# A change to a kernel

A Trainium2 kernel in raw Bass. Each change is traced through the code before it is run; then its result is given, and at the end why.

## The inputs

From the reference program:

~~~python
kernel_name = 'mk_gnn_resnorm_d1_gnn_r32_4e9b6c'
_drawn_inputs = setup_inputs
def setup_inputs(seed: int=0):
    np.random.seed(seed)
    _w = jnp.asarray
    def _rec_inputs():
        import jax
        import jax.numpy as jnp
        _gk = jax.random.key(seed)
        x = -0.000202 + 1 * jax.random.normal(jax.random.fold_in(_gk, 1), (3125, 128), jnp.float32)
        _s = jax.random.randint(jax.random.fold_in(_gk, 2), (25000,), 0, 3125, jnp.int32)
        _d = jax.random.randint(jax.random.fold_in(_gk, 3), (25000,), 0, 3125, jnp.int32)
        _loop = jnp.arange(3125, dtype=jnp.int32)
        src = jnp.concatenate([_s, _d, _loop])
        dst = jnp.concatenate([_d, _s, _loop])
        _o = jnp.argsort(dst, stable=True)
        src = src[_o]
        dst = dst[_o]
        edge_attr_128 = -8.513e-05 + 0.999844 * jax.random.normal(jax.random.fold_in(_gk, 12), (53125, 128), jnp.float32)
        return (x, src, dst, edge_attr_128)
    x, src, dst, edge_attr_128 = _rec_inputs()
    def _L0_gnn_setup():
        import jax, jax.numpy as jnp
        import numpy as np
        N_NODES = 50000
        N_EDGES = 20000
        EMB = 128
        BN_EPS = 1e-05
        key = jax.random.key(seed)
        ks = jax.random.split(key, 8)
        node_feat = jax.random.normal(ks[0], (N_NODES, EMB), dtype=jnp.float32)
        edge_feat = jax.random.normal(ks[1], (N_EDGES, EMB), dtype=jnp.float32)
        src = jax.random.randint(ks[2], (N_EDGES,), 0, N_NODES, dtype=jnp.int64)
        dst = jax.random.randint(ks[3], (N_EDGES,), 0, N_NODES, dtype=jnp.int64)
        eps = jnp.zeros((1,), dtype=jnp.float32)
        W1 = jax.random.normal(ks[4], (EMB, 2 * EMB), dtype=jnp.float32) * (1.0 / np.sqrt(EMB))
        b1 = jnp.zeros((2 * EMB,), dtype=jnp.float32)
        gamma = jnp.ones((2 * EMB,), dtype=jnp.float32)
        beta = jnp.zeros((2 * EMB,), dtype=jnp.float32)
        W2 = jax.random.normal(ks[5], (2 * EMB, EMB), dtype=jnp.float32) * (1.0 / np.sqrt(2 * EMB))
        b2 = jnp.zeros((EMB,), dtype=jnp.float32)
        return {'node_feat': node_feat, 'edge_feat': edge_feat, 'src': src, 'dst': dst, 'eps': eps, 'W1': W1, 'b1': b1, 'gamma': gamma, 'beta': beta, 'W2': W2, 'b2': b2}
    _L0_gnn_all = _L0_gnn_setup()
    _L0_gnn_in = {k: v for k, v in _L0_gnn_all.items() if k in ('eps', 'W1', 'b1', 'gamma', 'beta', 'W2', 'b2')}
    del _L0_gnn_all
    return {'x': x, 'src': src, 'dst': dst, 'edge_attr_128': edge_attr_128, 'L0_gnn_eps': _L0_gnn_in['eps'], 'L0_gnn_W1': _L0_gnn_in['W1'], 'L0_gnn_b1': _L0_gnn_in['b1'], 'L0_gnn_gamma': _L0_gnn_in['gamma'], 'L0_gnn_beta': _L0_gnn_in['beta'], 'L0_gnn_W2': _L0_gnn_in['W2'], 'L0_gnn_b2': _L0_gnn_in['b2']}
def setup_inputs(seed=0):
    import zlib
    import numpy as np
    out = dict(_drawn_inputs(seed))
    spreads = {'L0_gnn_b1': (0.0, 0.1),
     'L0_gnn_gamma': (1.0, 0.2),
     'L0_gnn_beta': (0.0, 0.1),
     'L0_gnn_b2': (0.0, 0.1)}
    factors = {}
    for name, (base, spread) in spreads.items():
        noise = np.random.default_rng([zlib.crc32(name.encode()), seed]).standard_normal(out[name].shape)
        drawn = base * np.exp(spread * noise) if base else spread * noise
        out[name] = jnp.asarray(drawn.astype(out[name].dtype))
    for name, factor in factors.items():
        out[name] = (out[name] * factor).astype(out[name].dtype)
    return out
~~~

## The kernel

This version passes the check below. Parts that the changes do not touch are left out, as marked.

~~~python
import itertools
from contextlib import ExitStack
import numpy as np
import concourse.bass as bass
from concourse import mybir
ALU = mybir.AluOpType
ACT = mybir.ActivationFunctionType
AX_X = mybir.AxisListType.X
F32 = mybir.dt.float32
F16 = mybir.dt.float16
BF16 = mybir.dt.bfloat16
I32 = mybir.dt.int32
P = 128
BANK = 512
LN_EPS = 1e-5
BN_EPS = 1e-5
ROWS = 2
GROUP = P * ROWS
WIN = 20
WIN_A = 12
FROM_B = 5
WIN_B = 15
GROUPS_C = 158
BLOCKS_C = (12, 12, 17, 25, 30, 30, 22, 10)
CHUNK = 2
CHUNKS = 4
SLOTS = 7
BATCH = 4
BATCHES = 3
CARRY = 8
RING_K = 8
AHEAD = 4
BANKS_C = 3
ACC = 3
SUMS = 5
BANKS_S = 3
LAG = 2
SETTLE = 2
MARGIN = 30
SPARE = 72
LOADS = 16
PAD = 8192
PARTS = 3
FIRST = 17
SLOTS_W = (2, 6, 10, 14, 18)
SUMMED = (0, 1, 2, 3)
SPLITS_W = (19, 22, 26)
RESTS_W = (8, 11, 14, 17)
ROWS_W = (4, 7, 10, 13, 16, 20)
COLUMNS_W = (4, 22, 26, 50, 56, 62)
SCALES_W = (7, 31, 35, 58, 64, 70)
STAGES_G = (16, 48, 96)
STAGES_W = (6, 33, 54)
W_LISTS = 4
W_CLAMP = 2
W_TESTS = 72
PORT = 14
BATCHES_G = 2
KEEP = 0
KEEP_FROM = 0
ROUNDS = 16
SUM = 670
COUNT = 750
KEPT = 0
HITS = 2280
HITS_W = 16
GAP = 6
GATHER_FIRST = 20000
ACT_FROM = 5
FILL_HEAD = 14
FILLS = ((6, 2), (9, 1))
LOAD_0 = 16
def lay_out(inputs):
    x, src, dst, edge = (np.asarray(inputs[name]) for name in ("x", "src", "dst", "edge_attr_128"))
    n, d = x.shape
    e = src.shape[0]
    nt, g = -(-n // P), -(-e // GROUP)
    def listed(v):
        return np.pad(v, (0, g * GROUP - e), mode="edge").reshape(g, ROWS, P).transpose(2, 0, 1).reshape(P, g * ROWS)
    def spread(v):
        return np.broadcast_to(v, (P, v.shape[0]))
    heads = np.concatenate([listed(dst)[:, :ROWS * FIRST], listed(src)[:, :ROWS * FIRST], spread(dst[::GROUP][:FIRST])], axis=1)
    rows = np.pad(x, ((0, nt * P - n), (0, 0))).reshape(nt, P, d).transpose(1, 0, 2).reshape(P, nt * d)
    edges = np.pad(edge, ((0, g * GROUP - e), (0, 0))).reshape(g, ROWS, P, d).transpose(2, 0, 1, 3).reshape(P, g * ROWS * d)
    laid = {"x": x, "x_columns": x.T, "x_rows": rows, "src_lists": listed(src), "dst_lists": listed(dst),
            "dst_firsts": dst[::GROUP], "head_lists": heads, "edge_lists": edges}
    for name in ("L0_gnn_eps", "L0_gnn_W1", "L0_gnn_b1", "L0_gnn_gamma", "L0_gnn_beta", "L0_gnn_W2", "L0_gnn_b2"):
        laid[name] = np.asarray(inputs[name])
    return {name: np.ascontiguousarray(v) for name, v in laid.items()}
def gnn_layer(nc, E, x, xt, xp, src, dst, starts, heads, edge, eps, w1, b1, gamma, beta, w2, b2, out):
    N, D = x.shape
    H = w1.shape[1]
    HH = H // P
    NT = -(-N // P)
    NL = N - (NT - 1) * P
    NB = -(-N // BANK)
    G = -(-E // GROUP)
    GL = E - (G - 1) * GROUP
    T = G * ROWS
    GC = GROUPS_C
    NG = G - GC
    F = len(BLOCKS_C)
    ENDS = [sum(BLOCKS_C[:f + 1]) for f in range(F)]
    def nominal(g):
        return g * GROUP * N // E
    STARTS = [0] + [2 * ((nominal(g) - MARGIN) // 2) for g in ENDS[:-1]]
    CNT = 2 * -(-(nominal(GC - 1) + 1 + MARGIN + WIN) // 2)
    SIZES = [hi - lo for lo, hi in zip(STARTS, STARTS[1:] + [CNT])]
    KEYS_A = NT * WIN_A
    KEYS_B = NT * WIN_B
    KEYS_E = KEYS_B + KEYS_B % 2
    KEYS = NT * WIN
    UNITS = NT * PARTS
    def spans(c_at):
        return [c_at[g - 1] + SETTLE for g in ENDS[:-1]] + [G]
    def share(ready, w):
        for f in range(F - 1):
            if ready[f] <= w < ready[f + 1]:
                n, i = ready[f + 1] - ready[f], w - ready[f]
                return f, UNITS * i // n, UNITS * (i + 1) // n
        return 0, 0, 0
    def arrange():
        order = [(w + 1) * NG // G > w * NG // G for w in range(G)]
        total = 0
        for _ in range(ROUNDS):
            ready = spans([w for w in range(G) if not order[w]])
            step = (total - GATHER_FIRST) / (NG - 1)
            old, now, m, n, order = order, 0, 0, 0, []
            for w in range(G):
                if total:
                    gathered = n < NG - 1 and (m == GC or now >= GATHER_FIRST + n * step) or w == G - 1
                else:
                    gathered = old[w]
                f, u0, u1 = share(ready, w)
                own = SUM if gathered else SUM + COUNT + KEPT * (KEEP_FROM <= m < KEEP)
                now += max(own, HITS * (w < HITS_W)) + (u1 - u0) * (SIZES[f] + GAP)
                order.append(gathered)
                m, n = m + (not gathered), n + gathered
            total = now
        return order
    IN_WINDOW = arrange()
    C_AT = [w for w in range(G) if not IN_WINDOW[w]]
    G_AT = [w for w in range(G) if IN_WINDOW[w]]
    C_OF = {w: m for m, w in enumerate(C_AT)}
    G_OF = {w: n for n, w in enumerate(G_AT)}
    READY = spans(C_AT)
    def units(w):
        return share(READY, w)
    ROW_PIECES = [(t, t + 4) for t in range(0, NT - 5, 4)] + [(NT - 5, NT - 3), (NT - 3, NT - 1), (NT - 1, NT)]
    EARLY = STARTS[-1] // BANK
    KB = -(-GC // CARRY)
    assert D == P and H == HH * P and 0 < GL and GC % 2 == 0 and ENDS[-1] == GC and BANK == 4 * P
    assert KEYS <= BANK and max(SIZES) <= BANK and C_AT[0] == 0 and G_AT[-1] == G - 1 and GC % CHUNK == 0
    assert NG > SLOTS and 4 * (NB - 1) + 1 == NT
    def width(b):
        return min(BANK, N - b * BANK)
    def rows_of(t):
        return NL if t == NT - 1 else P
    out_v = out.rearrange("p (t d) -> p t d", d=D)
    with ExitStack() as ctx:
        def sb(name, shape, dt=F32):
            return ctx.enter_context(nc.sbuf_tensor(name, shape, dt))
        def sem(name):
            return ctx.enter_context(nc.semaphore(name))
        big = sb("big", [P, NT * CNT // 2])
        at = [0]
        def part(n):
            v = big[:, at[0]:at[0] + n]
            at[0] += n
            assert at[0] <= NT * CNT // 2
            return v
        cnt = big[:, :].bitcast(F16).rearrange("p (t n) -> p t n", t=NT)
        hT = part(HH * N).rearrange("p (h n) -> p h n", h=HH)
        oN = part(NT * D).rearrange("p (t d) -> p t d", d=D)
        hit_all = part(NB * BANK).rearrange("p (b n) -> p b n", b=NB)
        msg = part(ROWS * D).rearrange("p (j d) -> p j d", d=D)
        grow = part(ROWS * D).rearrange("p (j d) -> p j d", d=D)
        iota_n = part(BANK)
        zeros = part(P)
        dcol = part(T)
        rl = part(2 * BANK).rearrange("p (a n) -> p a n", a=2)
        bst = part(HH * NB * 6).rearrange("p (h b s) -> p h b s", h=HH, b=NB)
        lst = part(NT * 6).rearrange("p (t s) -> p t s", s=6)
        lag = part(NT * 2).rearrange("p (t s) -> p t s", s=2)
        lsd, lrs, lnb = (part(NT) for _ in range(3))
        bag = part(HH * 2).rearrange("p (h s) -> p h s", s=2)
        sd, rsd, scl, ms, sft = (part(HH) for _ in range(5))
        def corner(i, n):
            end = ((NT - i) * CNT - SPARE) // 2
            return big[:, end - n:end]
        LAP = E // N
        LAPS = -(-G // LAP)
        assert E == N * LAP and GROUP % LAP * (LAP - 1) < LAP
        dst_l = corner(0, T).bitcast(I32)
        src_l = corner(1, GC * ROWS).bitcast(I32)
        hi = corner(2, GC * ROWS).bitcast(I32)
        starts_l = corner(3, G).bitcast(I32)
        heads_l = corner(11, (2 * ROWS + 1) * FIRST).bitcast(I32)
        dst_h, src_h = (heads_l[:, i * ROWS * FIRST:(i + 1) * ROWS * FIRST] for i in range(2))
        starts_h = heads_l[:, 2 * ROWS * FIRST:]
        same = corner(4, GC)
        gap = corner(5, G - 1)
        past = corner(6, GC)
        least_first, most_first = (corner(i, LAPS * LAP)[0:1, :].bitcast(I32) for i in (7, 8))
        strays = corner(9, G)[0:1, :]
        minus = corner(10, P // 2).bitcast(BF16)
        CORNER = next(m for m in range(GC) if nominal(m) + MARGIN + WIN > CNT - SPARE - 2 * (T + 1))
        xN = sb("xN", [P, NT, D])
        xr = sb("xr", [P, NT, D])
        x3_room = sb("x3_room", [P, NT * D // 2])
        x3 = x3_room[:, :].bitcast(BF16).rearrange("p (t d) -> p t d", d=D)
        aggT = sb("aggT", [P, N + WIN])
        w1_sb = sb("w1_sb", [P, H])
        w2_sb = sb("w2_sb", [P, HH, D])
        col = sb("col", [P, 3, HH])
        ones = sb("ones", [P, P])
        ident = sb("ident", [P, P])
        iota_w = sb("iota_w", [P, ROWS, WIN_B])
        iota_k = sb("iota_k", [P, KEYS_A], F16)
        iota_b = sb("iota_b", [P, KEYS_E], F16)
        iota_c = sb("iota_c", [P, CARRY, NT], F16)
        pads = sb("pads", [P, ROWS])
        b2_l = sb("b2_l", [P, D])
        eps_1 = sb("eps_1", [P, 2])
# ... lines 225 to 229 left out
        TESTS = 10
# ... lines 231 to 239 left out
        ebuf = sb("ebuf", [P, CHUNKS, CHUNK, ROWS * D])
        egat = sb("egat", [P, SLOTS, ROWS * D])
        hit_c = sb("hit_c", [P, BATCHES, BATCH * ROWS, WIN_B])
        hit_g = sb("hit_g", [P, BATCHES_G, BATCH * ROWS, WIN_B])
        hit_k = sb("hit_k", [P, RING_K, KEYS_A + KEYS_E], F16)
        hit_l = sb("hit_l", [P, RING_K, ROWS, P], F16)
        hit_n = sb("hit_n", [P, 2, CARRY, NT], F16)
        tick = sb("tick", [P, 2])
        epsc = sb("epsc", [P, 2])
        warm = sb("warm", [1, 1])
        ps = ctx.enter_context(nc.psum_tensor("ps", [P, 8, BANK], F32))
        def sum_of(w):
            at = w % 2 * BANK // 2
            return ps[:, SUMS + w // 2 % BANKS_S, at:at + WIN]
# ... lines 254 to 339 left out
        rows_written = sem("rows_written")
        slot_gathered = [sem(f"slot_gathered{k}") for k in range(SLOTS)]
        chunk_loaded = [sem(f"chunk_loaded{a}") for a in range(CHUNKS)]
        slot_loaded = [sem(f"slot_loaded{k}") for k in range(SLOTS)]
        def upper(v):
            return v.bitcast(BF16).rearrange("p t (d two) -> p t d two", two=2)[:, :, :, 1]
        block = ctx.enter_context(nc.Block())
        edge_g = edge.rearrange("p (g c) -> p g c", c=ROWS * D)
        def pieces(b):
            return 4 * b, min(4 * b + 4, NT)
        def columns_of(g):
            return max(0, nominal(g) - MARGIN) // BANK, min(N - 1, nominal(g) + MARGIN + WIN) // BANK
        early_g = columns_of(GC)[0]
        T_ORDER = [0] + [b for i in range(NB) for b in (early_g + i, 1 + i) if (b < NB if b >= early_g else b == 1 + i)]
        T_ORDER = list(dict.fromkeys(T_ORDER))
        X_AT = list(ROWS_W)
        T_AT = list(COLUMNS_W)
        SCALE_AT = list(SCALES_W)
        SLOT_AT = list(SLOTS_W)
        CHUNK_AT = [CHUNK * c - (5 if c < 12 else 6 if c == 12 else 7) for c in range(3, GC // CHUNK)]
        W_WEIGHTS = 40
        assert len(SLOT_AT) == SLOTS - 2 and len(set(CHUNK_AT)) == len(CHUNK_AT)
        SUM_B = list(SUMMED)
        SPLIT_B = [b for b in range(NB) if b not in SUM_B]
        SPLIT_AT = list(SPLITS_W)
        REST_AT = list(RESTS_W)
        LAST_AT = [w + 2 for w in REST_AT]
        def store_of(w):
            return next(m for m in range(GC) if C_AT[m] >= w)
        assert len(SPLIT_AT) == len(SPLIT_B) and len(REST_AT) == len(SUM_B) and G % 2 == 0 and LAG == 2 and len(T_AT) == len(SCALE_AT) == len(X_AT) == NB - 1 and CHUNKS == 4
        STAGES = list(STAGES_G) + [GC]
        def stage_of(g):
            return next(k for k, end in enumerate(STAGES) if g < end)
        assert all(width(b) == BANK for b in SUM_B) and LAST_AT[-1] < READY[1]
        def load_from(g):
            return 0 if g < LOAD_0 else max(LOAD_0, g - g % LOADS)
        def load_to(g):
            return LOAD_0 if g < LOAD_0 else min(g - g % LOADS + LOADS, GC)
        assert G_AT[0] > 1 and W_CLAMP < min(G_AT[0], C_AT[LOADS]) + LAG
        def light(w):
            return w in G_OF or C_OF[w] % BATCH == BATCH - 1
        def lights(w, n):
            return list(itertools.islice((v for v in range(w, G) if light(v)), n))
        PLACES_AT, CARRY_AT, KEYS_AT = zip(*(lights(w, 3) for w in STAGES_W))
        TEST_AT = lights(W_TESTS, 15)[::2]
        ADD_AT = [next(w for w in range(READY[f] + 1, G) if light(w)) for f in range(1, F - 1)] + [G + 1]
        W_LAST = W_TESTS - 2
        assert FIRST == STAGES[0] + 1 and STAGES[0] == LOADS == LOAD_0
        assert W_LISTS + 1 < G_AT[0]
        TEST_F = next(f for f in range(1, F) if READY[f] + 8 > TEST_AT[-1])
        W_WORST = READY[TEST_F] + 8
        W_SHARED = W_WORST + 4
        assert TEST_AT[-1] < W_WORST and W_SHARED + 2 < READY[TEST_F + 1]
        assert TEST_AT[-1] + LAG < C_AT[CORNER] and W_LISTS < PLACES_AT[0] and KEYS_AT[-1] < W_TESTS
        @block.sync
        def _(sp):
            sp.dma_start(heads_l, heads).then_inc(heads_loaded, 16)
            def rows_piece(b):
                t0, t1 = pieces(b)
                sp.dma_start(xN[:, t0:t1, :], xp[:, t0 * D:t1 * D].rearrange("p (t d) -> p t d", d=D)).then_inc(x_loaded[b], 16)
            def columns_piece(b):
                v = slice(b * BANK, b * BANK + width(b))
                sp.dma_start(aggT[:, v], xt[:, v]).then_inc(columns_loaded[b], 16)
            def chunk(c):
                sp.dma_start(ebuf[:, c % CHUNKS, :, :],
                             edge_g[:, c * CHUNK:(c + 1) * CHUNK, :]).then_inc(chunk_loaded[c % CHUNKS], 16)
            def slot(n):
                sp.dma_start(egat[:, n % SLOTS, :], edge_g[:, GC + n, :]).then_inc(slot_loaded[n % SLOTS], 16)
            chunk(0)
            slot(0)
# ... lines 410 to 418 left out
            for w in range(G):
# ... lines 420 to 428 left out
                if w in G_OF:
                    if G_OF[w] + SLOTS < NG:
                        sp.wait_ge(window_summed, w + 1)
                        slot(G_OF[w] + SLOTS)
                elif C_OF[w] in CHUNK_AT:
                    sp.wait_ge(window_summed, w + 1)
# ... lines 435 to 445 left out
                def group(g):
                    sp.dma_start(ebuf[:, 0, 0, :], edge_g[:, g, :]).then_inc(gen_edges_loaded, 16)
# ... lines 448 to 469 left out
        def _(pool):
# ... lines 471 to 486 left out
            def gather(to, ix, op=ALU.bypass):
                pool.sem_inc(gather_released, 1)
                return nc.gpsimd.indirect_dma_start(to, None, x[:, :], bass.IndirectOffsetOnAxis(ap=ix, axis=0),
                                                    compute_op=op)
            pool.wait_ge(sources_loaded, 16)
            for n in range(NG):
                k = n % SLOTS
                pool.wait_ge(slot_loaded[k], 16 * (n // SLOTS) + 16)
                for j in range(ROWS):
                    m = n * ROWS + j
# ... lines 497 to 526 left out
            def scale_x(b, scaled):
                v = aggT[:, b * BANK:b * BANK + width(b)]
                nc.scalar.activation(v, v, ACT.Copy, scale=eps_1[:, 1:2]).then_inc(scaled, 1)
            def store(made, stored):
                for n in range(NB * HH):
                    b, h = n // HH, n % HH
                    act.wait_ge(made, n + 1)
                    nc.scalar.activation(hT[:, h, b * BANK:b * BANK + width(b)], ps[:, n % BANKS_C, 0:width(b)],
                                         ACT.Identity, bias=col[:, 0, h:h + 1]).then_inc(stored, 1)
# ... lines 536 to 588 left out
            def deviation(a):
                t0, t1 = ROW_PIECES[a]
                r = rows_of(t1 - 1)
                act.wait_ge(row_moments_made, t1)
                nc.scalar.activation(lsd[0:r, t0:t1], lag[0:r, t0:t1, 1], ACT.Sqrt,
                                     bias=epsc[0:r, 1:2]).then_inc(row_deviations_made, 1)
            def normalise(a):
                t0, t1 = ROW_PIECES[a]
                r = rows_of(t1 - 1)
                act.wait_ge(row_shifts_made, a + 1)
                for t in range(t0, t1):
                    k = (t - t0) * D
                    nc.scalar.activation(oN[0:r, t, :], ps[0:r, (a + 4) % 8, k:k + D], ACT.Identity,
                                         scale=lrs[0:r, t:t + 1], bias=lnb[0:r, t:t + 1]).then_inc(rows_normalised, 1)
# ... lines 603 to 609 left out
        def _(pe):
            def fill(bank, n, v=iota_b[:, :]):
                for _ in range(n):
                    nc.tensor.matmul(ps[:, bank, 0:KEYS_B], v[:, 0:P], v[:, 0:KEYS_B], start=True, stop=True,
                                     skip_group_check=True)
            pe.wait_ge(head_filler_made, 1)
            fill(0, FILL_HEAD, hit_k[:, RING_K - 1, :])
            pe.wait_ge(iotas_made, 3)
            def sum_rest(i):
                b = SUM_B[i]
                t0, t1 = pieces(b)
                pe.wait_ge(x_loaded[b], 16)
                if i == 0:
                    pe.wait_ge(minus_made, 1)
                if i > 0:
                    pe.wait_ge(x_last_stored, i)
                nc.tensor.matmul(ps[:, ACC + 1, :], ident[:, :], xN[:, t0:t1, :].rearrange("p t d -> p (t d)"),
                                 start=True, stop=False, skip_group_check=True)
                nc.tensor.matmul(ps[:, ACC + 1, :].rearrange("p (t d) -> p t d", d=D), minus, upper(xN[:, t0:t1, :]),
                                 start=False, stop=False, skip_group_check=True).then_inc(x_rest_summed, 1)
            def sum_last(i):
                t0, t1 = pieces(SUM_B[i])
                pe.wait_ge(x_rest_stored, i + 1)
                nc.tensor.matmul(ps[:, ACC + 1, :].rearrange("p (t d) -> p t d", d=D), minus, upper(xr[:, t0:t1, :]),
                                 start=False, stop=True, skip_group_check=True).then_inc(x_last_summed, 1)
            def hidden(n0, n1, complete, made, stored):
                for n in range(n0, n1):
                    b, h = n // HH, n % HH
                    pe.wait_ge(complete, b + 1)
                    if n >= BANKS_C:
                        pe.wait_ge(stored, n - BANKS_C + 1)
                    nc.tensor.matmul(ps[:, n % BANKS_C, 0:width(b)], w1_sb[:, h * P:(h + 1) * P],
                                     aggT[:, b * BANK:b * BANK + width(b)], start=True,
                                     stop=True).then_inc(made, 1)
# ... lines 644 to 664 left out
            def edge_sum(w, j, rows_v, hits_v):
                c0, n = (0, WIN_A) if j == 0 else (FROM_B, WIN_B)
                last = nc.tensor.matmul(sum_of(w)[:, c0:c0 + n], rows_v[:, j * D:(j + 1) * D], hits_v[:, 0:n],
                                        start=(w % 2 == 0 and j == 0), stop=(j == ROWS - 1),
                                        skip_group_check=True)
                if j == ROWS - 1:
                    last.then_inc(window_summed, 1)
            def counted(m):
                return ps[:, m % BANKS_C, 0:KEYS].rearrange("p (t n) -> p t n", n=WIN)
            def counts_a(m):
# ... lines 675 to 678 left out
                if m > 0:
                    if (m - 1) % CARRY == 0:
                        pe.wait_ge(carry_hits_made, (m - 1) // CARRY + 1)
                    nc.tensor.matmul(counted(m)[:, :, 0], hit_l[:, (m - 1) % RING_K, 1, :],
                                     hit_n[:, (m - 1) // CARRY % 2, (m - 1) % CARRY, :], start=True, stop=False,
                                     skip_group_check=True)
                nc.tensor.matmul(counted(m)[:, :, 0:WIN_A], hit_l[:, m % RING_K, 0, :],
                                 hit_k[:, m % RING_K, 0:KEYS_A].rearrange("p (t n) -> p t n", n=WIN_A),
                                 start=(m == 0), stop=False, skip_group_check=True)
            def counts_b(m):
                nc.tensor.matmul(counted(m)[:, :, FROM_B:WIN], hit_l[:, m % RING_K, 1, :],
                                 hit_k[:, m % RING_K, KEYS_A:KEYS_A + KEYS_B].rearrange("p (t n) -> p t n", n=WIN_B),
                                 start=False, stop=True, skip_group_check=True).then_inc(counts_made, 1)
            for w in range(G):
# ... lines 693 to 697 left out
                if w in G_OF:
                    n = G_OF[w]
                    k = n % SLOTS
                    if n % BATCH == 0:
                        pe.wait_ge(slot_hits_made, n // BATCH + 1)
                    pe.wait_ge(slot_gathered[k], 32 * (n // SLOTS) + 32)
                    rows_v = egat[:, k, :]
                    hits = hit_g[:, n // BATCH % BATCHES_G, :, :]
# ... lines 706 to 739 left out
            def preload(a0, a1):
                for a in range(a0, a1):
                    t0, t1 = ROW_PIECES[a]
                    r = rows_of(t1 - 1)
                    nc.tensor.matmul(ps[0:r, (a + 4) % 8, 0:(t1 - t0) * D], ident[0:r, 0:r],
                                     xN[0:r, t0:t1, :].rearrange("p t d -> p (t d)"), start=True, stop=False,
                                     skip_group_check=True)
            def products():
                for a, (t0, t1) in enumerate(ROW_PIECES):
                    b = t0 // 4
                    pe.wait_ge(relu_half0_made, b + 1 + max(0, b + 1 - ACT_FROM))
                    pe.wait_ge(relu_half1_made, min(b + 1, ACT_FROM))
                    for t in range(t0, t1):
                        r = rows_of(t)
                        k = (t - t0) * P
                        for h in range(HH):
                            last = nc.tensor.matmul(ps[0:r, (a + 4) % 8, k:k + D], hT[:, h, t * P:t * P + r], w2_sb[:, h, :],
                                                    start=False, stop=(h == HH - 1), skip_group_check=True)
                    last.then_inc(rows_made, 1)
# ... lines 759 to 792 left out
        def _(dve):
            nc.vector.memset(hit_k[:, RING_K - 1, :], 1.0).then_inc(head_filler_made, 1)
            nc.vector.memset(epsc[:, 0:1], BN_EPS).then_inc(bounds_made, 1)
            nc.vector.memset(epsc[:, 1:2], LN_EPS).then_inc(bounds_made, 1)
            nc.vector.memset(aggT[:, N:N + WIN], 0.0).then_inc(bounds_made, 1)
            nc.vector.memset(over[:, :], -1.0).then_inc(bounds_made, 1)
            for k, v in enumerate((WIN_A - 1, WIN - 1, WIN, -1, 0, 0, FROM_B)):
                nc.vector.memset(limit[:, k:k + 1], float(v)).then_inc(bounds_made, 1)
            dst_g = dst_l.rearrange("p (g t) -> p g t", t=ROWS)
            src_g = src_l.rearrange("p (g t) -> p g t", t=ROWS)
            rel_g = rel[:, :].rearrange("p (g t) -> p g t", t=ROWS)
            hi_g = hi.rearrange("p (g t) -> p g t", t=ROWS)
            dst_hg = dst_h.rearrange("p (g t) -> p g t", t=ROWS)
            src_hg = src_h.rearrange("p (g t) -> p g t", t=ROWS)
            key_g = key[:, :, :].rearrange("p (g t) two -> p g t two", t=ROWS)
            lo_g = lo[:, :, :].rearrange("p (g t) two -> p g t two", t=ROWS)
            def nearness(g0, g1, made=rel_made):
                n = g1 - g0
                ends, firsts_p = (dst_g, starts_l) if g0 else (dst_hg, starts_h)
                nc.vector.tensor_tensor(rel_g[:, g0:g1, :], ends[:, g0:g1, :],
                                        firsts_p[:, g0:g1].unsqueeze(2).to_broadcast([P, n, ROWS]),
                                        ALU.subtract).then_inc(made, 1)
            def stage_places(k):
                g0, g1 = ([0] + STAGES)[k:k + 2]
                nearness(g0, g1)
                nc.vector.tensor_scalar(hi_g[:, g0:g1, :], (src_g if g0 else src_hg)[:, g0:g1, :], 7, None,
                                        ALU.arith_shift_right).then_inc(places_made, 1)
            def stage_keys(k):
                g0, g1 = ([0] + STAGES)[k:k + 2]
                n = g1 - g0
                dve.wait_ge(places_made, k + 1)
                dve.wait_ge(rel_made, k + 1)
                for t, span in ((0, WIN_A), (1, WIN_B)):
                    nc.vector.scalar_tensor_tensor(out=key_g[:, g0:g1, t, :], in0=hi_g[:, g0:g1, t].unsqueeze(2).to_broadcast([P, n, 2]),
                                                   scalar=float(span), in1=rel_g[:, g0:g1, t].unsqueeze(2).to_broadcast([P, n, 2]),
                                                   op0=ALU.mult, op1=ALU.add).then_inc(key_made, 1)
                nc.vector.scalar_tensor_tensor(out=lo[:, ROWS * g0:ROWS * g1, :],
                                               in0=hi[:, ROWS * g0:ROWS * g1].unsqueeze(2).to_broadcast([P, ROWS * n, 2]),
                                               scalar=float(-P),
                                               in1=(src_l if g0 else src_h)[:, ROWS * g0:ROWS * g1].unsqueeze(2).to_broadcast([P, ROWS * n, 2]),
                                               op0=ALU.mult, op1=ALU.add).then_inc(lo_made, 1)
            def stage_carry(k):
                g0, g1 = ([0] + STAGES)[k:k + 2]
                dve.wait_ge(places_made, k + 1)
                ends, firsts_p = (dst_g, starts_l) if g0 else (dst_hg, starts_h)
                nc.vector.tensor_tensor(same[:, g0:g1], ends[:, g0:g1, 1], firsts_p[:, g0 + 1:g1 + 1],
                                        ALU.is_equal).then_inc(same_made, 1)
                dve.wait_ge(same_made, k + 1)
                nc.vector.scalar_tensor_tensor(out=carry[:, g0:g1], in0=hi_g[:, g0:g1, 1], scalar=1.0, in1=same[:, g0:g1],
                                               op0=ALU.add, op1=ALU.mult).then_inc(carry_made, 1)
            def clamp(v, g0, g1, done):
                low = firsts[:, g0:g1]
                nc.vector.tensor_tensor(low, v, least_first[:, g0:g1], ALU.max).then_inc(lows_made, 1)
                dve.wait_ge(lows_made, done + 1)
                nc.vector.tensor_tensor(low, low, most_first[:, g0:g1], ALU.min).then_inc(lows_made, 1)
            rel_s = rel[:, :].rearrange("p (g t) -> p t g", t=ROWS)
            def find(k, v, op):
                nc.vector.tensor_reduce(found[:, k:k + 1], v, AX_X, op).then_inc(tests_made, 1)
            def find_first_rows():
                dve.wait_ge(rel_made, len(STAGES))
                dve.wait_ge(rel_gathered_made, 1)
                find(0, rel_s[:, 0, :], ALU.max)
                find(5, rel_s[:, 0, :], ALU.min)
            def find_second_rows():
                find(1, rel_s[:, 1, :], ALU.max)
                find(6, rel_s[:, 1, :], ALU.min)
            def find_gaps():
                nc.vector.tensor_tensor(gap, starts_l[:, 1:G], starts_l[:, 0:G - 1], ALU.subtract).then_inc(tests_made, 1)
                dve.wait_ge(tests_made, 5)
                find(2, gap, ALU.max)
            def find_past(t, done):
                dve.wait_ge(tests_made, done)
                nc.vector.tensor_tensor(past, rel_s[:, t, 0:GC], gap[:, 0:GC], ALU.subtract).then_inc(tests_made, 1)
                dve.wait_ge(tests_made, done + 1)
                find(3 + t, past, ALU.max)
            def find_strays():
                dve.wait_ge(lows_made, 4)
                nc.vector.tensor_tensor(strays, starts_l[0:1, :], firsts[:, :], ALU.not_equal).then_inc(tests_made, 1)
                dve.wait_ge(bounds_made, 11)
                dve.wait_ge(tests_made, 11)
                nc.vector.tensor_reduce(over[0:1, 7:8], strays, AX_X, ALU.max).then_inc(tests_made, 1)
                nc.vector.tensor_copy(over[0:1, 8:9], starts_l[0:1, 0:1]).then_inc(tests_made, 1)
            def find_worst():
                nc.vector.tensor_tensor(over[:, 0:5], found[:, 0:5], limit[:, 0:5], ALU.subtract).then_inc(tests_made, 1)
                nc.vector.tensor_tensor(over[:, 5:7], limit[:, 5:7], found[:, 5:7], ALU.subtract).then_inc(tests_made, 1)
                dve.wait_ge(tests_made, 15)
                nc.vector.tensor_reduce(over[:, TESTS:TESTS + 1], over[:, 0:TESTS], AX_X, ALU.max).then_inc(worst_found, 1)
                dve.wait_ge(worst_found, 1)
                nc.vector.tensor_scalar(over[:, TESTS + 1:TESTS + 2], over[:, TESTS:TESTS + 1], 0.5, None,
                                        ALU.is_gt).then_inc(worst_found, 1)
            def hits(r, n, to):
                near = r.rearrange("p (g t) -> p g t", t=ROWS).unsqueeze(3).to_broadcast([P, n, ROWS, WIN_B])
                return nc.vector.tensor_tensor(to[:, 0:n * ROWS, :].rearrange("p (g t) c -> p g t c", t=ROWS),
                                               iota_w[:, :, :].unsqueeze(1).to_broadcast([P, n, ROWS, WIN_B]), near, ALU.is_equal)
            def hits_c(b):
                if b >= BATCHES:
                    dve.wait_ge(window_summed, C_AT[BATCH * (b - BATCHES + 1) - 1] + 1)
                n = min(BATCH, GC - b * BATCH)
                dve.wait_ge(rel_made, stage_of(b * BATCH + n - 1) + 1)
                hits(rel[:, ROWS * b * BATCH:ROWS * (b * BATCH + n)], n, hit_c[:, b % BATCHES, :, :]).then_inc(chunk_hits_made, 1)
            def hits_g(b):
                if b >= BATCHES_G:
                    dve.wait_ge(window_summed, G_AT[BATCH * (b - BATCHES_G + 1) - 1] + 1)
                g = GC + b * BATCH
                n = min(BATCH, G - 1 - g)
                if n:
                    last = hits(rel[:, ROWS * g:ROWS * (g + n)], n, hit_g[:, b % BATCHES_G, :, :])
                if g + BATCH >= G:
                    dve.wait_ge(last_made, 2)
                    last = hits(rel_last[:, :], 1, hit_g[:, b % BATCHES_G, n * ROWS:, :])
                last.then_inc(slot_hits_made, 1)
            def hits_k(m):
                r = m % RING_K
                if m == RING_K - 2:
                    dve.wait_ge(window_summed, 1)
                if m >= RING_K:
                    dve.wait_ge(counts_made, m - RING_K + 3)
                if m in [0] + STAGES[:-1]:
                    dve.wait_ge(key_made, 2 * stage_of(m) + 2)
                    dve.wait_ge(lo_made, stage_of(m) + 1)
                def pairs(v):
                    return v.rearrange("p (n two) -> p n two", two=2)
                keys = key[:, 2 * m:2 * m + 4, :].rearrange("p (g j) two -> p g j two", j=ROWS)
                nc.vector.tensor_tensor(hit_k[:, r:r + 2, 0:KEYS_A].rearrange("p g (n two) -> p g n two", two=2),
                                        pairs(iota_k[:, 0:KEYS_A]).unsqueeze(1).to_broadcast([P, 2, KEYS_A // 2, 2]),
                                        keys[:, :, 0, :].unsqueeze(2).to_broadcast([P, 2, KEYS_A // 2, 2]),
                                        ALU.is_equal).then_inc(first_keys_made, 1)
                if m < PORT:
                    dve.wait_ge(first_keys_made, m // 2 + 1)
                nc.vector.tensor_tensor(hit_k[:, r:r + 2, KEYS_A:KEYS_A + KEYS_E].rearrange("p g (n two) -> p g n two", two=2),
                                        pairs(iota_b[:, :]).unsqueeze(1).to_broadcast([P, 2, KEYS_E // 2, 2]),
                                        keys[:, :, 1, :].unsqueeze(2).to_broadcast([P, 2, KEYS_E // 2, 2]),
                                        ALU.is_equal)
                nc.vector.tensor_tensor(hit_l[:, r:r + 2, :, :].rearrange("p g j (n two) -> p (g j) n two", two=2),
                                        pairs(iota_k[:, 0:P]).unsqueeze(1).to_broadcast([P, 2 * ROWS, P // 2, 2]),
                                        lo[:, 2 * m:2 * m + 4, :].unsqueeze(2).to_broadcast([P, 2 * ROWS, P // 2, 2]),
                                        ALU.is_equal).then_inc(key_hits_made, 2)
            def hits_n(b):
                if b >= 2:
                    dve.wait_ge(counts_made, CARRY * (b - 1) + 1)
                n = min(CARRY, GC - b * CARRY)
                dve.wait_ge(carry_made, stage_of(b * CARRY + n - 1) + 1)
                k = carry[:, b * CARRY:b * CARRY + n]
                nc.vector.tensor_tensor(hit_n[:, b % 2, 0:n, :], iota_c[:, 0:n, :],
                                        k.unsqueeze(2).to_broadcast([P, n, NT]), ALU.is_equal
                                        ).then_inc(carry_hits_made, 1)
            def rest(b):
                t0, t1 = pieces(b)
                dve.wait_ge(x_loaded[b], 16)
                nc.vector.tensor_tensor(xr[:, t0:t1, :], xN[:, t0:t1, :], upper(xN[:, t0:t1, :]),
                                        ALU.subtract).then_inc(x_rest_made, 1)
            def part_3(b):
                t0, t1 = pieces(b)
                v = xr[:, t0:t1, :]
                dve.wait_ge(x_rest_made, SPLIT_B.index(b) + 1)
                nc.vector.tensor_tensor(x3[:, t0:t1, :], v, upper(v), ALU.subtract).then_inc(x_last_made, 1)
            def add_block(f, done):
                dve.wait_ge(block_multiplied, f + 1)
                dve.wait_ge(window_added, done)
                v = aggT[:, STARTS[f]:STARTS[f] + SIZES[f]]
                nc.vector.tensor_tensor(v, v, ps[:, ACC + f % 2, 0:SIZES[f]], ALU.add).then_inc(block_added, 1)
            dve.wait_ge(constants_made, 2)
            nc.vector.tensor_scalar(ident[:, :], ident[:, :], 0.0, None, ALU.is_equal).then_inc(ident_made, 1)
            dve.wait_ge(ident_made, 1)
            nc.vector.tensor_scalar(minus, ident[:, :], -1.0, None, ALU.mult).then_inc(minus_made, 1)
            dve.wait_ge(heads_loaded, 16)
            stage_places(0)
            dve.wait_ge(bands_made, 2)
            dve.wait_ge(iotas_made, 4)
            hits_c(0)
            stage_keys(0)
            hits_k(0)
            clamp(starts_h[0:1, 0:LOADS], 0, LOADS, 0)
            stage_carry(0)
            hits_n(0)
            hits_k(2)
            for w in range(G + LAG):
                for v in (w - LAG - 1, w - LAG) if w > LAG and (w - LAG) % 2 == 1 else ():
                    if v in C_OF:
                        g = C_OF[v]
                        n = g - load_from(g)
                        if n == 0:
                            dve.wait_ge(lows_made, 2 if g < LOADS else 4)
                            regs_c = [dve.alloc_register(f"first_c{g}_{i}") for i in range(load_to(g) - g)]
                            dve.load(regs_c, firsts[0:1, g:g + len(regs_c)])
                            lows_c = [nc.snap(r, donate=True, min_val=0, max_val=N - 1) for r in regs_c]
                        first = lows_c[n]
                    else:
                        g = GC + G_OF[v]
                        n = g % LOADS
                        if n == 0 or G_OF[v] == 0:
                            dve.wait_ge(lows_made, 4)
                            regs_g = [dve.alloc_register(f"first_g{g}_{i}") for i in range(LOADS)]
                            dve.load(regs_g, firsts[0:1, g - n:g - n + LOADS])
                            lows_g = [nc.snap(r, donate=True, min_val=0, max_val=N - 1) for r in regs_g]
                        first = lows_g[n]
                    b0, b1 = columns_of(g)
                    if v < 4 * NB or b0 != b1:
                        dve.wait_ge(x_scaled, max(T_ORDER.index(b) for b in range(b0, b1 + 1)) + 1)
                    if v % 2 == 0:
                        dve.wait_ge(window_summed, v + 2)
                    if v > 0:
                        dve.wait_ge(window_added, v)
                    to = aggT[:, bass.ds(first, WIN)]
                    nc.vector.tensor_tensor(to, to, sum_of(v), ALU.add).then_inc(window_added, 1)
                if w in C_OF:
                    m = C_OF[w]
                    if m % 2 == 0 and m + AHEAD < GC:
                        hits_k(m + AHEAD)
                    if m % BATCH == 1 and m + BATCH - 1 < GC:
                        hits_c(m // BATCH + 1)
                    if m % CARRY == 2 and m // CARRY + 1 < KB:
                        hits_n(m // CARRY + 1)
                elif w in G_OF and G_OF[w] % BATCH == 1 and G_OF[w] + BATCH - 1 < NG:
                    hits_g(G_OF[w] // BATCH + 1)
                if w in PLACES_AT:
                    stage_places(PLACES_AT.index(w) + 1)
                if w in CARRY_AT:
                    stage_carry(CARRY_AT.index(w) + 1)
                if w in KEYS_AT:
                    stage_keys(KEYS_AT.index(w) + 1)
                if w == W_LISTS:
                    dve.wait_ge(lists_loaded, 48)
                    nearness(GC, G, rel_gathered_made)
                if w == W_LISTS + 1:
                    dve.wait_ge(rel_gathered_made, 1)
                    hits_g(0)
                if w == W_CLAMP:
                    dve.wait_ge(firsts_loaded, 16)
                    clamp(firsts[:, LOADS:G], LOADS, G, 2)
                if w in SPLIT_AT:
                    rest(SPLIT_B[SPLIT_AT.index(w)])
                if w - 1 in SPLIT_AT:
                    part_3(SPLIT_B[SPLIT_AT.index(w - 1)])
                if w == W_LAST:
                    dve.wait_ge(constants_made, 1)
                    nc.vector.tensor_scalar(pads[:, :], pads[:, :], float(GL), float(-PAD), ALU.is_ge,
                                            ALU.mult).then_inc(last_made, 1)
                    dve.wait_ge(last_made, 1)
                    nc.vector.tensor_tensor(rel_last[:, :], rel[:, T - ROWS:T], pads[:, :], ALU.add).then_inc(last_made, 1)
                if w == TEST_AT[0]:
                    find_first_rows()
                if w == TEST_AT[1]:
                    find_second_rows()
                if w == TEST_AT[2]:
                    find_gaps()
                if w == TEST_AT[3]:
                    find_past(0, 6)
                if w == TEST_AT[4]:
                    find_past(1, 8)
                if w == TEST_AT[5]:
                    find_strays()
                if w == TEST_AT[6]:
                    find_worst()
                if w == TEST_AT[7]:
                    nc.vector.memset(cnt[:, :, CNT - SPARE:CNT], 0.0).then_inc(spare_zeroed, 1)
                if w == W_SHARED:
                    dve.wait_ge(worst_shared, 1)
                    nc.vector.tensor_scalar(wide[:, :], ps[:, ACC + (TEST_F + 1) % 2, 0:1], 0.5, None,
                                            ALU.is_gt).then_inc(wide_made, 1)
                    dve.wait_ge(wide_made, 1)
                    nc.vector.memset(tick[:, 0:1], 0.0).then_inc(path_known, 1)
                if w in ADD_AT:
                    add_block(ADD_AT.index(w), (w - LAG + 1) // 2 * 2)
                    if w == ADD_AT[F - 2]:
                        dve.wait_ge(block_added, F - 1)
                        nc.vector.memset(tick[:, 1:2], 0.0).then_inc(sums_complete, EARLY)
            def hidden_stats(stored):
                for n in range(NB * HH):
                    b, h = n // HH, n % HH
                    dve.wait_ge(stored, n + 1)
                    nc.vector.bn_stats(bst[:, h, b, :],
                                       hT[:, h, b * BANK:b * BANK + width(b)]).then_inc(hidden_stats_made, 1)
            def last_sums():
                add_block(F - 1, G)
                dve.wait_ge(block_added, F)
                nc.vector.memset(tick[:, 0:1], 0.0).then_inc(sums_complete, NB - EARLY)
            dve.wait_ge(path_known, 1)
            flag = dve.value_load(wide[0:1, 0:1], min_val=0, max_val=1)
            with dve.If(flag == 0):
                last_sums()
                hidden_stats(hidden_stored)
            with dve.Else():
                last_sums()
                dve.wait_ge(gen_lists_loaded, 32)
                nc.vector.memset(zeros, 0.0).then_inc(gen_zeros_made, 1)
                nc.vector.tensor_copy(dcol, dst_again).then_inc(gen_columns_made, 1)
                dve.wait_ge(gen_columns_made, 1)
                nc.vector.tensor_tensor(dcol[:, T - ROWS:T], dcol[:, T - ROWS:T], pads[:, :],
                                        ALU.add).then_inc(gen_columns_made, 1)
                dve.wait_ge(gen_columns_made, 2)
                dve.wait_ge(gen_iota_made, 1)
                dve.wait_ge(gen_x_scaled, NB)
                with dve.Fori(0, G) as g:
                    dve.wait_ge(gen_edges_loaded, g * 16 + 16)
                    dve.wait_ge(gen_rows_gathered, g * 32 + 32)
                    for j in range(ROWS):
                        dve.wait_ge(gen_products_made, g * ROWS + (j + 1))
                        nc.vector.tensor_tensor(msg[:, j, :], ebuf[:, 0, 0, j * D:(j + 1) * D], grow[:, j, :],
                                                ALU.add).then_inc(gen_messages_made, 1)
                        for b in range(NB):
                            last = nc.vector.tensor_scalar(hit_all[:, b, :], iota_n, float(b * BANK),
                                                           dcol[:, bass.ds(g * ROWS + j, 1)], ALU.add, ALU.is_equal)
                        dve.wait_ge(gen_messages_made, g * ROWS + (j + 1))
                        last.then_inc(gen_hits_made, 1)
                dve.wait_ge(gen_products_made, G * ROWS + 2)
                for b in range(NB):
                    v = aggT[:, b * BANK:b * BANK + width(b)]
                    nc.vector.tensor_tensor(v, v, ps[:, b, 0:width(b)], ALU.add).then_inc(gen_sums_complete, 1)
                hidden_stats(gen_hidden_stored)
            dve.wait_ge(hidden_stats_made, NB * HH)
            for h in range(HH):
                nc.vector.bn_aggr(bag[:, h, :],
                                  bst[:, h, :, :].rearrange("p b s -> p (b s)")).then_inc(hidden_moments_made, 1)
            dve.wait_ge(deviation_made, 1)
            nc.vector.reciprocal(rsd[:, :], sd[:, :]).then_inc(scale_steps, 1)
            dve.wait_ge(scale_steps, 1)
            nc.vector.tensor_tensor(scl[:, :], rsd[:, :], col[:, 1, :], ALU.mult).then_inc(scale_steps, 1)
            dve.wait_ge(scale_steps, 2)
            nc.vector.tensor_tensor(ms[:, :], bag[:, :, 0], scl[:, :], ALU.mult).then_inc(scale_steps, 1)
            dve.wait_ge(scale_steps, 3)
            nc.vector.tensor_tensor(sft[:, :], col[:, 2, :], ms[:, :], ALU.subtract).then_inc(scale_steps, 1)
            dve.wait_ge(scale_steps, 4)
            for b in range(ACT_FROM):
                r = rl[:, b % 2, 0:width(b)]
                hb = hT[:, 1, b * BANK:b * BANK + width(b)]
                if b >= 2:
                    dve.wait_ge(relu_half1_made, b - 1)
                nc.vector.tensor_scalar(r, hb, scl[:, 1:2], sft[:, 1:2], ALU.mult, ALU.add).then_inc(half1_scaled, 1)
                dve.wait_ge(half1_scaled, b + 1)
                nc.vector.tensor_scalar(hb, r, 0.0, None, ALU.max).then_inc(relu_half1_made, 1)
            def stats(a):
                t0, t1 = ROW_PIECES[a]
                r = rows_of(t1 - 1)
                dve.wait_ge(rows_made, a + 1)
                for t in range(t0, t1):
                    k = (t - t0) * D
                    nc.vector.bn_stats(lst[0:r, t, :], ps[0:r, (a + 4) % 8, k:k + D]).then_inc(row_stats_made, 1)
            def moments(a):
                t0, t1 = ROW_PIECES[a]
                r = rows_of(t1 - 1)
                for t in range(t0, t1):
                    dve.wait_ge(row_stats_made, t + 1)
                    nc.vector.bn_aggr(lag[0:r, t, :], lst[0:r, t, :]).then_inc(row_moments_made, 1)
            def shifts(a):
                t0, t1 = ROW_PIECES[a]
                r = rows_of(t1 - 1)
                dve.wait_ge(row_deviations_made, a + 1)
                nc.vector.reciprocal(lrs[0:r, t0:t1], lsd[0:r, t0:t1]).then_inc(row_inverses_made, 1)
                dve.wait_ge(row_inverses_made, a + 1)
                nc.vector.scalar_tensor_tensor(out=lnb[0:r, t0:t1], in0=lag[0:r, t0:t1, 0], scalar=-1.0,
                                               in1=lrs[0:r, t0:t1], op0=ALU.mult,
                                               op1=ALU.mult).then_inc(row_shifts_made, 1)
# ... lines 1146 to 1157 left out
def kernel(**inputs):
# ... lines 1159 to 1164 left out
    for name, a in lay_out(inputs).items():
        arrays[f"in_{name}_dram"] = a
        args.append(nc.dram_tensor(f"in_{name}_dram", a.shape, _mybir.dt.from_np(a.dtype), kind="ExternalInput").ap())
    n, d = inputs["x"].shape
    nt = -(-n // P)
    out = nc.dram_tensor("out_0_dram", (P, nt * d), _mybir.dt.float32, kind="ExternalOutput").ap()
# ... lines 1171 to 1175 left out
~~~

## The check

Each version is built for the chip and then run in the instruction-level simulator with its race detector on. The run must end, and the outputs must be finite and agree with the reference within bounds. A version can fail by a data race, a semaphore race, a deadlock, NaN or inf, wrong values, a read of memory that it has not written, or a refusal by the build. The simulator fills memory that was never written with NaN and refuses most reads of bytes that still belong to an earlier tile.

## Change 1, to the kernel above

~~~diff
--- before.py
+++ after.py
@@ -24,12 +24,12 @@
 BLOCKS_C = (12, 12, 17, 25, 30, 30, 22, 10)
 CHUNK = 2
 CHUNKS = 4
-SLOTS = 7
+SLOTS = 5
 BATCH = 4
 BATCHES = 3
 CARRY = 8
-RING_K = 8
-AHEAD = 4
+RING_K = 10
+AHEAD = 6
 BANKS_C = 3
 ACC = 3
 SUMS = 5
@@ -42,7 +42,7 @@
 PAD = 8192
 PARTS = 3
 FIRST = 17
-SLOTS_W = (2, 6, 10, 14, 18)
+SLOTS_W = (2, 6, 10)
 SUMMED = (0, 1, 2, 3)
 SPLITS_W = (19, 22, 26)
 RESTS_W = (8, 11, 14, 17)
@@ -50,8 +50,8 @@
 COLUMNS_W = (4, 22, 26, 50, 56, 62)
 SCALES_W = (7, 31, 35, 58, 64, 70)
 STAGES_G = (16, 48, 96)
-STAGES_W = (6, 33, 54)
-W_LISTS = 4
+STAGES_W = (3, 33, 54)
+W_LISTS = 2
 W_CLAMP = 2
 W_TESTS = 72
 PORT = 14
@@ -966,6 +966,7 @@
             stage_carry(0)
             hits_n(0)
             hits_k(2)
+            hits_k(4)
             for w in range(G + LAG):
                 for v in (w - LAG - 1, w - LAG) if w > LAG and (w - LAG) % 2 == 1 else ():
                     if v in C_OF:
~~~

### Trace

1. The diff, in order.
   - `SLOTS` 7→5: shapes `egat`, and sets the number of `slot_loaded` and `slot_gathered` semaphores and the modulus n % SLOTS.
   - `RING_K` 8→10: shapes `hit_k` and `hit_l`, the modulus m % RING_K, the filler index RING_K - 1 and two DVE waits.
   - `AHEAD` 4→6: which pair `hits_k` makes inside the loop.
   - `SLOTS_W` loses 14 and 18: initial slot loads on SP.
   - `STAGES_W[0]` 6→3: `PLACES_AT[0]`, `CARRY_AT[0]`, `KEYS_AT[0]`.
   - `W_LISTS` 4→2: the lists_loaded wait, `nearness(GC, G)`, and `hits_g(0)` at w=3.
   - An added `hits_k(4)` before the DVE loop.

2. Sizes. N=3125, E=53125, so G=208, GC=158, NG=50, NT=25, KEYS_A=300, KEYS_B=375, KEYS_E=376. `arrange()` names none of the changed constants, so the order is the same as before. By hand: for w<16 each window costs at least 2280, and `share` gives nothing below READY[0], which is at least 13. Thus now=2280·w, and the first w with now ≥ 20000 is w=9 (20520), so G_AT[0]=9. The step is several thousand ns. Taking a total near 440000, it is about 8600, so G_AT[1] is about 13. That gives C_AT[8]=8, C_AT[9]=10, C_AT[10]=11.

3. Asserts. len(SLOT_AT)=3 equals SLOTS-2. NG=50>5. `W_LISTS + 1 < G_AT[0]` is 3<9. `W_LISTS < PLACES_AT[0]`: the first light window from 3 is w=3 (m=3, 3%4==3), so 2<3. These hold.

4. SBUF space, in bytes per partition.
   - The growth is hit_k 2·1352=2704 plus hit_l 2·512=1024, less egat 2·1024=2048, a net 1680.
   - Printed totals before: CNT=2416, so big is 120800; xN and xr 25600; x3_room 6400; aggT 12580; weights through eps_1 about 5496; ebuf 8192; egat 7168; hit_c 1440; hit_g 960; hit_k 10816; hit_l 4096; hit_n 800; ticks about 20. The sum is about 204368.
   - Left-out declarations (rel, key, lo, carry, firsts and small ones) come to about 5800 if rel is 1664, key and lo 1264 each, carry 316 to 632 and firsts 832. That makes about 210200 before and about 211900 after.
   - The Trainium skill's SBUF page gives about 208 KiB usable, 212992. About 1.1 KB stays free, but the left-out declarations are estimated, so a small risk remains open.

5. Does the ring of 10 alias? `hit_k[:, r:r + 2, ...]` with even m gives r in {0,2,4,6,8}, so r+2 ≤ 10. The pairs made are 0, 2, 4 before the loop, then m+6 for even m: 6 at m=0, 8 at m=2, up to 156 at m=150; m=152 fails 158<158. Every pair is made once, so the added `hits_k(4)` fills exactly the gap left by AHEAD=6.

6. Is a slot rewritten while PE reads it? `dve.wait_ge(counts_made, m - RING_K + 3)`: pair 10 waits for 3, meaning counts_b(0), (1), (2) are complete. The last reader of `hit_l` slot 1 is counts_a(2), through `(m - 1) % RING_K`, and it precedes counts_b(2) on PE. A middle trip, pair 60 into slots 0,1, waits for 53: the old occupants are 50 and 51, the last reader counts_a(52), which the 53rd increment covers. Pair 156 waits for 149, over occupants 146, 147 and reader 148. Closed by that wait.

7. Can that wait deadlock? Pair m+6 is issued at C_AT[m] and waits for counts_made ≥ m-1. AHEAD-RING_K is -4 both before and after, so at each window the waited value is the same, while PE has two more groups of hits available. Nothing new is demanded of PE.

8. The head filler sits in slot 9: `memset(hit_k[:, RING_K - 1, :], 1.0)`, read by `fill(0, FILL_HEAD, ...)`. Slots 8,9 are first written by pair 8, where `m == RING_K - 2` makes DVE wait for window_summed ≥ 1. Those fills precede window 0's sums in PE order, and the tensor page says matmuls complete in program order. Pair 8 is issued at w=2, and window 0 needs only hits from before the loop. No cycle there; pairs 0 to 6 do not touch slot 9.

9. The added `hits_k(4)` itself. Its keys are key[:, 8:12] and lo[:, 8:12], stage 0 (groups 0..15); key_made and lo_made were waited for at m=0 on the same engine. With m<PORT it waits for first_keys_made ≥ 3, and it is the third call, whose own first instruction supplies the third increment. Pair 12 waits for 7 as the seventh call. The operands have the same form as in `hits_k(2)`.

10. Does stage 1 arrive before its reader? `hits_k(16)` is now issued at m=10, w=11, and waits for key_made ≥ 4 and lo_made ≥ 2. DVE must itself issue `stage_keys(1)` in an earlier iteration. lights(3,3): w=3 (m=3), w=7 (m=7), w=9 (gathered). KEYS_AT[0]=9<11. `hits_n(2)` at w=11 needs carry stage 1, issued at w=7. The old start of 6 would have given 7, 9, 12, too late for AHEAD=6, so this hunk is needed and sufficient. `hits_c(4)` at m=13 is later still.

11. Later stages: pair 48 moves to m=42, pair 96 to m=90. KEYS_AT[1] is the third light window from 33; counted windows with m%4==3 alone put three in about a dozen count windows, and gathered ones shorten that, so it is near 41, before C_AT[42] near 52. The third, from 54, is far before C_AT[90]. No self-wait.

12. Who writes the lists before w=3? `dve.wait_ge(lists_loaded, 48)` at w=2 precedes `stage_places(1)` at w=3 in DVE program order. The issue of those loads is left out. `nearness(GC, G)` writes rel columns for groups 158..207, stage 1 those for 16..47, disjoint. `hits_g(0)` at w=3 waits for rel_gathered_made ≥ 1 and writes a fresh buffer. `clamp` at w=2 keeps its own firsts_loaded wait.

13. Could DVE's earlier stop at w=2 starve PE into a cycle with SP? By then hits_c(1) (m=1) and pairs 0..8 are issued, so PE can go on through several windows; the six sums in three banks also give slack. CHUNK_AT's SP waits for window_summed 2 and 4 can be met. No cycle shows in printed lines.

14. Slots. Pool waits `slot_loaded[k]` ≥ 16·(n//5)+16; PE waits slot_gathered ≥ 32·(n//5)+32. SP reloads n+5 only after `window_summed, w + 1` of window n, which itself followed the gathers, so no two loads of one slot are in flight. First reload: n=5 at w=9. Last: n=49 at G_AT[44]. The initial slots 2, 3, 4 have the three SLOT_AT positions 2, 6, 10, all before G_AT[2]; the issuing lines are left out. Slot n≥5 is loaded at G_AT[n-5]<G_AT[n], so SP never waits on a window that needs its own later load.

15. Weighing. No ordering fault is found. The riskiest new access is the earlier key-stage read at w=11, closed by KEYS_AT[0]=9; the ring reuse is closed by the counts_made wait. The remaining doubts are SBUF room of roughly 1 KB and the unseen list loads. The forecast is a pass.

Verdict before the run: it passes the check (chance of passing: 82 in 100).

### Result

The version passed the check. It also gave the right result on a Trainium2 chip.

## Why change 1 passed

A near version deadlocked:

~~~text
DeadlockException: Deadlock detected!
simulate(): machine quiescent with 7 timeline(s) still parked — deadlock:
  Core 0: DVE waits for an instruction of its own.
  The program has branches, so an instruction said to be still to come may never run.
  Core 0: DVE is stuck at I-5100 (EventSemaphore, just before kernel.py:916): key_made (Sem137) is 2 and must be >= 4. DVE I-5109 (TensorScalarPtr, kernel.py:826) would add 1, but comes 7 instructions after this wait, on the same engine; 5 more instructions would add to it.
[cut]
~~~

From that version to this one:

~~~diff
--- before.py
+++ after.py
@@ -51,6 +51,6 @@
 SCALES_W = (7, 31, 35, 58, 64, 70)
 STAGES_G = (16, 48, 96)
-STAGES_W = (6, 33, 54)
-W_LISTS = 4
+STAGES_W = (3, 33, 54)
+W_LISTS = 2
 W_CLAMP = 2
 W_TESTS = 72
~~~

The riskiest place is `hits_k(16)`, the first pair of stage 1. With `AHEAD = 6` it is issued at m=10, which is w=11. There DVE executes `dve.wait_ge(key_made, 2 * stage_of(m) + 2)`, a wait for 4, and only `stage_keys(1)`, on DVE itself, raises the count from 2 to 4.

With `STAGES_W = (3, 33, 54)`, `lights(3, 3)` is 3, 7, 9, so `stage_keys(1)` runs at w=9, ahead of the wait. `W_LISTS = 2` goes with it: `stage_places(1)` at w=3 needs the lists, and the assert `W_LISTS < PLACES_AT[0]` reads 2<3.

The near version kept 6. `lights(6, 3)` is 7, 9, 12, so the keys came at w=12, after w=11. Its message says exactly this: `key_made (Sem137) is 2 and must be >= 4`, and the increment "comes 7 instructions after this wait, on the same engine". In the printed code the wait is followed by the `lo_made` wait, three `tensor_tensor`, the two waits and one `tensor_tensor` of `hits_n(2)`, the two waits of `stage_keys(1)` and then its `scalar_tensor_tensor`. That is ten source calls, so the message's 7 does not count each of them, but the order is the same.

The deciding rule, from the code and the message: an engine's in-order stream cannot pass a wait whose only increments stand later in that same stream.

The trace in hindsight. Step 10 decided it: windows 3, 7, 9 against 7, 9, 12, with the wait at w=11, which the near version's message confirms. Recounting gives the same 1680 bytes of growth, the counts 3, 53 and 149, and G_AT[0]=9.

Step 4 rested partly on a guess at left-out declarations; the pass settles that the buffers fit. Steps 12 and 14 left the issue of the list and slot loads unseen, and step 11's "near 41" was an estimate; the pass shows no fault from either.

To carry over. When a change makes an engine prepare data further ahead, find the first call that crosses into the next stage and check that this engine's own producer for that stage stands earlier in its program, counting the windows by hand.
